# A change to a kernel

A Trainium2 kernel in raw Bass. Each change is traced through the code before it is run; then its result is given, and at the end why.

## The inputs

From the reference program:

~~~python
kernel_name = 'mk_xattn_seq_d1_seqx_r4_2725b1'
~~~

The reference program's inputs, by name, type and shape:

~~~text
x: float32 [32, 256, 256]
ctx_1024: float32 [32, 256, 256]
L0_xattn_W_qkv: float32 [768, 256]
L0_xattn_b_qkv: float32 [768]
L0_xattn_W_o: float32 [256, 256]
L0_xattn_b_o: float32 [256]
L0_xattn_ln_gamma: float32 [256]
L0_xattn_ln_beta: float32 [256]
~~~

## The kernel

This version passes the check below.

~~~python
from contextlib import ExitStack
import concourse.bass as bass
from concourse import mybir
F32 = mybir.dt.float32
F32R = mybir.dt.float32r
ALU = mybir.AluOpType
ACT = mybir.ActivationFunctionType
AX = mybir.AxisListType
P = 128
B = 32
S = 256
D = 256
H = 16
DK = D // H
KT = D // P
GROUPS = 4
GH = H // GROUPS
PAIRS = H // 2
MP = PAIRS // KT
HALF = 64
PARTS = 3 * DK
ROWS = PARTS + 2
EPS = 1e-5
SCALE = 1.0 / DK ** 0.5
BANKS = 3
SHARED = [
    (0, 0, "qk0", 1), (0, 1, "max_turn1", -1), (0, 2, "stack", 0, 6), (0, 3, "stack", 0, 7),
    (1, 0, "qk1", 1), (1, 1, "stack", 1, 0), (1, 2, "out_turn", -2, 0), (1, 2, "out_turn", -2, 1), (1, 3, "stack", 1, 1),
    (2, 0, "v", 0), (2, 1, "max_turn0", 0), (2, 1, "ctx_turn", -2), (2, 2, "stack", 1, 2), (2, 3, "stack", 1, 3),
    (3, 0, "out_proj", -2), (3, 1, "stack", 1, 4), (3, 3, "stack", 1, 5), (3, 3, "nothing", 0),
]
FIRST_SLOT, LAST_SLOT = -1, B + 2
LOOP_FROM, LOOP_TO = 4, B - 4
def live(batch):
    return not isinstance(batch, int) or 0 <= batch < B
def uses_at(g, i):
    return [(k, use) for k, use in enumerate(SHARED) if use[0] == g and use[1] == i]
def last_use(n, k):
    slot, k = n, k - BANKS
    while True:
        if k < 0:
            slot, k = slot - 1, k + len(SHARED)
        if isinstance(slot, int) and slot < FIRST_SLOT:
            return None
        if SHARED[k][2] != "nothing" and live(slot + SHARED[k][3]):
            return slot, SHARED[k]
        k -= BANKS
def wait(eng, sem, value):
    if not isinstance(value, int) or value > 0:
        eng.wait_ge(sem, value)
def slots(eng, slot):
    for n in range(FIRST_SLOT, LOOP_FROM):
        slot(n, n % 2)
    with eng.Fori(LOOP_FROM, LOOP_TO, 2) as n:
        slot(n, 0)
        slot(n + 1, 1)
    for n in range(LOOP_TO, LAST_SLOT + 1):
        slot(n, n % 2)
def xattn_kernel(nc, x_t, c_t, x, w, b_q_k, b_v, rows, select, ident_in, ones_rows_in, out):
    with ExitStack() as ctx:
        def sb(name, shape, dt=F32):
            return ctx.enter_context(nc.sbuf_tensor(name, shape, dt))
        def sem(name):
            return ctx.enter_context(nc.semaphore(name))
        w_raw = sb("w_raw", [P, KT, 4, D])
        w_hi = sb("w_hi", [P, KT, 4, D], F32R)
        w_lo = sb("w_lo", [P, KT, 4, D], F32R)
        sel_raw = sb("sel_raw", [P, 4, MP, P])
        sel = sb("sel", [P, 4, MP, P], F32R)
        bias_qk = sb("bias_qk", [P, 2 * KT])
        bias_v = sb("bias_v", [P, KT])
        bias_v_wide = sb("bias_v_wide", [P, KT, P])
        row_params = sb("row_params", [P, 3, D])
        bias_out = sb("bias_out", [P, D])
        ident = sb("ident", [P, P])
        ones_rows = sb("ones_rows", [P, 1])
        xc_raw = [sb(f"xc_raw{p}", [P, 2, KT, S]) for p in range(2)]
        xc_hi = [sb(f"xc_hi{p}", [P, 2, KT, S], F32R) for p in range(2)]
        xc_lo = [sb(f"xc_lo{p}", [P, 2, KT, S], F32R) for p in range(2)]
        qk_raw = [sb(f"qk_raw{m}", [P, 2, S]) for m in range(KT)]
        qk_hi = [sb(f"qk_hi{m}", [P, 2, S], F32R) for m in range(KT)]
        qk_lo = [sb(f"qk_lo{m}", [P, 2, S], F32R) for m in range(KT)]
        stack = [sb(f"stack{p}", [P, PAIRS, 2, S], F32R) for p in range(2)]
        v_ones = [sb(f"v_ones{p}", [P, KT, H, 2 * DK]) for p in range(2)]
        row_max = sb("row_max", [P, KT, 2, PAIRS])
        neg_max = [sb(f"neg_max{m}", [P, KT, 2, 2, MP]) for m in range(2)]
        neg_max_t = [sb(f"neg_max_t{m}", [4 * MP, S], F32R) for m in range(2)]
        probs = sb("probs", [P, 2 * GH, KT, S])
        ctx_t = [sb(f"ctx_t{p}", [P, GROUPS, S]) for p in range(2)]
        inv_sum = sb("inv_sum", [P, KT, H])
        context = sb("context", [P, KT, D])
        context_hi = sb("context_hi", [P, KT, S], F32R)
        context_lo = sb("context_lo", [P, KT, S], F32R)
        x_in = [sb(f"x_in{p}", [P, KT, D]) for p in range(2)]
        z = [sb(f"z{p}", [P, KT, D]) for p in range(2)]
        stats = sb("stats", [P, KT, 6])
        mean_var = [sb(f"mean_var{p}", [P, KT, 2]) for p in range(2)]
        log_var = sb("log_var", [P, KT])
        rstd = sb("rstd", [P, KT])
        eps_col = sb("eps_col", [P, 1])
        one_col = sb("one_col", [P, 1])
        normed = [sb(f"normed{p}", [P, KT, D]) for p in range(2)]
        max_dram = [nc.dram_tensor(f"max_dram{m}", [2, 2, MP * S], F32).ap() for m in range(2)]
        shared = [ctx.enter_context(nc.psum_tensor(f"shared{k}", [P, 512], F32)) for k in range(BANKS)]
        max_ps = [ctx.enter_context(nc.psum_tensor(f"max_ps{k}", [P, KT, S], F32)) for k in range(2)]
        score_ps = [ctx.enter_context(nc.psum_tensor(f"score_ps{k}", [P, KT, S], F32)) for k in range(2)]
        ctx_ps = ctx.enter_context(nc.psum_tensor("ctx_ps", [P, 512], F32))
        weights_in, consts_in, rows_in = sem("weights_in"), sem("consts_in"), sem("rows_in")
        weights_split, consts_done, ones_set = sem("weights_split"), sem("consts_done"), sem("ones_set")
        bias_prod, bias_out_done = sem("bias_prod"), sem("bias_out_done")
        xc_in = [sem(f"xc_in{p}") for p in range(2)]
        x_in_loaded = [sem(f"x_in_loaded{p}") for p in range(2)]
        xc_hi_done, xc_lo_done = sem("xc_hi_done"), sem("xc_lo_done")
        qk_full, qk_raw_done = sem("qk_full"), sem("qk_raw_done")
        stack_full, stack_done = sem("stack_full"), sem("stack_done")
        v_full, v_done = sem("v_full"), sem("v_done")
        max_t_full = [sem(f"max_t_full{m}") for m in range(2)]
        max_t_done = [sem(f"max_t_done{m}") for m in range(2)]
        out_turn_full, context_done = sem("out_turn_full"), sem("context_done")
        ctx_turn_full, context_lo_done = sem("ctx_turn_full"), sem("context_lo_done")
        out_full, z_done = sem("out_full"), sem("z_done")
        qk_hi_done, qk_lo_done = sem("qk_hi_done"), sem("qk_lo_done")
        max_full, max_done = sem("max_full"), sem("max_done")
        neg_hi_done, neg_lo_done = sem("neg_hi_done"), sem("neg_lo_done")
        max_out = [sem(f"max_out{m}") for m in range(2)]
        max_rows_in = [sem(f"max_rows_in{m}") for m in range(2)]
        score_full, exp_done = sem("score_full"), sem("exp_done")
        ctx_full, ctx_taken = sem("ctx_full"), sem("ctx_taken")
        inv_done, context_hi_done = sem("inv_done"), sem("context_hi_done")
        x_bias_done = sem("x_bias_done")
        stats_done, mean_var_done = sem("stats_done"), sem("mean_var_done")
        log_done, rstd_done = sem("log_done"), sem("rstd_done")
        norm_done, gamma_done, beta_done = sem("norm_done"), sem("gamma_done"), sem("beta_done")
        stored = [sem(f"stored{p}") for p in range(2)]
        block = ctx.enter_context(nc.Block())
        @block.sync
        def _(sp):
            def load_xc(b, par):
                wait(sp, xc_lo_done, 2 * (b - 1))
                sp.dma_start(xc_raw[par][:, 0], x_t[b].rearrange("(k p) s -> p k s", p=P)).then_inc(xc_in[par], 16)
                sp.dma_start(xc_raw[par][:, 1], c_t[b].rearrange("(k p) s -> p k s", p=P)).then_inc(xc_in[par], 16)
            def max_rows(b, par, half):
                wait(sp, max_t_done[half], b + 1)
                sp.dma_start(max_dram[half].rearrange("e a (j s) -> (e a j) s", s=S),
                             neg_max_t[half][:, :].bitcast(F32)).then_inc(max_out[half], 16)
                sp.wait_ge(max_out[half], 16 * (b + 1))
                for side in range(2):
                    row = HALF * side + PARTS
                    sp.dma_start(stack[par][row:row + 2, MP * half:MP * (half + 1), 0, :].bitcast(F32),
                                 max_dram[half][side].rearrange("a (j s) -> a j s", s=S)
                                 ).then_inc(max_rows_in[half], 16)
            def slot(n, par):
                if live(n - 1):
                    max_rows(n - 1, 1 - par, 1)
                if live(n + 3):
                    load_xc(n + 3, 1 - par)
                if live(n - 1):
                    wait(sp, z_done, n - 2)
                    sp.dma_start(x_in[1 - par][:, :, :], x[n - 1].rearrange("(t p) d -> p t d", p=P)
                                 ).then_inc(x_in_loaded[1 - par], 16)
                if live(n - 3):
                    wait(sp, beta_done, n - 2)
                    sp.dma_start(out[n - 3].rearrange("(t p) d -> p t d", p=P), normed[1 - par][:, :, :]
                                 ).then_inc(stored[1 - par], 16)
                if live(n):
                    max_rows(n, par, 0)
            sp.dma_start(w_raw[:, :, :, :], w.rearrange("(k p) a d -> p k a d", p=P)).then_inc(weights_in, 16)
            load_xc(0, 0)
            sp.dma_start(sel_raw[:, :, :, :], select).then_inc(consts_in, 16)
            sp.dma_start(bias_qk[:, :], b_q_k).then_inc(consts_in, 16)
            sp.dma_start(ones_rows[:, :], ones_rows_in).then_inc(consts_in, 16)
            load_xc(1, 1)
            sp.dma_start(bias_v[:, :], b_v).then_inc(rows_in, 16)
            sp.dma_start(row_params[:, :, :], rows.unsqueeze(0).broadcast_to([P, 3, D])).then_inc(rows_in, 16)
            sp.dma_start(ident[:, :], ident_in).then_inc(rows_in, 16)
            slots(sp, slot)
            for p in range(2):
                sp.wait_ge(stored[p], 16 * B // 2)
        @block.tensor
        def _(pe):
            def three_passes(dst, stationary, moving):
                terms = [(a, c, k) for k in range(KT) for a, c in ((0, 0), (1, 0), (0, 1))]
                for t, (a, c, k) in enumerate(terms):
                    mm = nc.tensor.matmul(dst, stationary[a](k), moving[c](k), start=t == 0, stop=t == len(terms) - 1)
                return mm
            def bank_read(n, k):
                last = last_use(n, k)
                if last is None:
                    return
                b, what = last[0] + last[1][3], last[1][2]
                if what in ("qk0", "qk1"):
                    pe.wait_ge(qk_raw_done, 2 * b + int(what[2]) + 1)
                elif what == "stack":
                    pe.wait_ge(stack_done, PAIRS * b + last[1][4] + 1)
                elif what == "v":
                    pe.wait_ge(v_done, b + 1)
                elif what in ("max_turn0", "max_turn1"):
                    pe.wait_ge(max_t_done[int(what[8])], b + 1)
                elif what == "out_turn":
                    pe.wait_ge(context_done, KT * b + last[1][4] + 1)
                elif what == "ctx_turn":
                    pe.wait_ge(context_lo_done, b + 1)
                else:
                    pe.wait_ge(z_done, b + 1)
            def shared_work(k, use, n, par):
                b, what = n + use[3], use[2]
                if what == "nothing" or not live(b):
                    return
                bp = (par + use[3]) % 2
                ps = shared[k % BANKS]
                if what in ("qk0", "qk1"):
                    m = int(what[2])
                    pe.wait_ge(xc_lo_done, 2 * (b + 1))
                    bank_read(n, k)
                    for a in range(2):
                        mm = three_passes(ps[:, a * S:(a + 1) * S],
                                          [lambda kt, a=a, t=t: t[:, kt, a, m * P:(m + 1) * P] for t in (w_hi, w_lo)],
                                          [lambda kt, a=a, t=t: t[bp][:, a, kt, :] for t in (xc_hi, xc_lo)])
                    mm.then_inc(qk_full, 1)
                elif what == "stack":
                    pair = use[4]
                    m, j = divmod(pair, MP)
                    pe.wait_ge(qk_lo_done, 2 * b + m + 1)
                    bank_read(n, k)
                    for a in range(2):
                        nc.tensor.matmul(ps[:, a * S:(a + 1) * S], sel[:, 2 * a, j, :], qk_hi[m][:, a, :],
                                         start=True, stop=False)
                        mm = nc.tensor.matmul(ps[:, a * S:(a + 1) * S], sel[:, 2 * a + 1, j, :], qk_lo[m][:, a, :],
                                              start=False, stop=True)
                    mm.then_inc(stack_full, 1)
                elif what == "v":
                    bank_read(n, k)
                    for t in range(KT):
                        mm = three_passes(ps[:, t * D:(t + 1) * D],
                                          [lambda kt, t=t, u=u: u[bp][:, 1, kt, t * P:(t + 1) * P] for u in (xc_hi, xc_lo)],
                                          [lambda kt, u=u: u[:, kt, 2, :] for u in (w_hi, w_lo)])
                    mm.then_inc(v_full, 1)
                elif what in ("max_turn0", "max_turn1"):
                    half = int(what[8])
                    pe.wait_ge(neg_lo_done, 2 * b + half + 1)
                    bank_read(n, k)
                    for t in range(KT):
                        mm = nc.tensor.transpose(ps[0:4 * MP, t * P:(t + 1) * P],
                                                 neg_max[half][:, t].rearrange("p e a j -> p (e a j)"), ident[:, :])
                    mm.then_inc(max_t_full[half], 1)
                elif what == "out_turn":
                    t = use[4]
                    pe.wait_ge(ctx_taken, GROUPS * (b + 1))
                    bank_read(n, k)
                    for g in range(GROUPS):
                        mm = nc.tensor.transpose(ps[:, g * P:(g + 1) * P], ctx_t[bp][:, g, t * P:(t + 1) * P], ident[:, :])
                    mm.then_inc(out_turn_full, 1)
                elif what == "ctx_turn":
                    pe.wait_ge(context_done, KT * (b + 1))
                    bank_read(n, k)
                    for k2 in range(KT):
                        for t in range(KT):
                            mm = nc.tensor.transpose(ps[:, k2 * S + t * P:k2 * S + (t + 1) * P],
                                                     context[:, t, k2 * P:(k2 + 1) * P], ident[:, :])
                    mm.then_inc(ctx_turn_full, 1)
                else:
                    pe.wait_ge(context_lo_done, b + 1)
                    bank_read(n, k)
                    for t in range(KT):
                        mm = three_passes(ps[:, t * D:(t + 1) * D],
                                          [lambda kt, t=t, u=u: u[:, kt, t * P:(t + 1) * P] for u in (context_hi, context_lo)],
                                          [lambda kt, u=u: u[:, kt, 3, :] for u in (w_hi, w_lo)])
                    mm.then_inc(out_full, 1)
            def slot(n, par):
                for g in range(GROUPS):
                    for i in range(GH):
                        c, pair, base = GH * g + i, 2 * g + i // 2, HALF * (i % 2)
                        if live(n):
                            if i % 2 == 0:
                                pe.wait_ge(stack_done, PAIRS * n + pair + 1)
                            wait(pe, max_done, H * n + c - 1)
                            for t in range(KT):
                                mm = nc.tensor.matmul(max_ps[c % 2][:, t, :],
                                                      stack[par][base:base + PARTS, pair, 0, t * P:(t + 1) * P],
                                                      stack[par][base:base + PARTS, pair, 1, :], start=True, stop=True)
                            mm.then_inc(max_full, 1)
                        if live(n - 1):
                            if g % 2 == 0 and i == 0:
                                pe.wait_ge(max_rows_in[g // 2], 32 * n)
                            wait(pe, exp_done, H * (n - 1) + c - 1)
                            for t in range(KT):
                                mm = nc.tensor.matmul(score_ps[c % 2][:, t, :],
                                                      stack[1 - par][base:base + ROWS, pair, 1, t * P:(t + 1) * P],
                                                      stack[1 - par][base:base + ROWS, pair, 0, :], start=True, stop=True)
                            mm.then_inc(score_full, 1)
                        if i == 1:
                            b, vg, bp = (n - 2, GROUPS - 1, par) if g == 0 else (n - 1, g - 1, 1 - par)
                            if live(b):
                                group = GROUPS * b + vg
                                pe.wait_ge(exp_done, GH * (group + 1))
                                pe.wait_ge(v_done, b + 1)
                                wait(pe, ctx_taken, group)
                                for t in range(KT):
                                    for j in range(GH):
                                        mm = nc.tensor.matmul(ctx_ps[32 * j:32 * j + 32, 0:S],
                                                              v_ones[bp][:, t, GH * vg + j, :],
                                                              probs[:, GH * (vg % 2) + j, t, :],
                                                              start=t == 0, stop=t == KT - 1)
                                mm.then_inc(ctx_full, 1)
                        for k, use in uses_at(g, i):
                            shared_work(k, use, n, par)
            pe.wait_ge(weights_split, 2)
            pe.wait_ge(consts_done, 2)
            for kt in range(KT):
                mm = nc.tensor.matmul(ctx_ps[:, 0:D], bias_v_wide[:, kt, :], w_raw[:, kt, 3, :],
                                      start=kt == 0, stop=kt == KT - 1)
            mm.then_inc(bias_prod, 1)
            slots(pe, slot)
        @block.scalar
        def _(act):
            def shared_read(k, use, n, par):
                b, what = n + use[3], use[2]
                if not live(b) or what in ("out_turn", "out_proj", "nothing"):
                    return
                bp = (par + use[3]) % 2
                ps = shared[k % BANKS]
                if what in ("qk0", "qk1"):
                    m = int(what[2])
                    act.wait_ge(qk_full, 2 * b + m + 1)
                    wait(act, qk_lo_done, 2 * b + m - 1)
                    nc.scalar.activation(qk_raw[m][:, 0, :], ps[:, 0:S], ACT.Identity, bias=bias_qk[:, 2 * m:2 * m + 1])
                    nc.scalar.activation(qk_raw[m][:, 1, :], ps[:, S:2 * S], ACT.Identity,
                                         bias=bias_qk[:, 2 * m + 1:2 * m + 2]).then_inc(qk_raw_done, 1)
                elif what == "stack":
                    act.wait_ge(stack_full, PAIRS * b + use[4] + 1)
                    nc.scalar.activation(stack[bp][:, use[4], :, :].rearrange("p a s -> p (a s)"), ps[:, :], ACT.Identity,
                                         bias=ones_rows[:, 0:1]).then_inc(stack_done, 1)
                elif what == "v":
                    act.wait_ge(v_full, b + 1)
                    nc.scalar.copy(v_ones[bp][:, :, :, 0:DK].rearrange("p t h d -> p (t h) d"),
                                   ps[:, :].rearrange("p (h d) -> p h d", d=DK)).then_inc(v_done, 1)
                elif what in ("max_turn0", "max_turn1"):
                    half = int(what[8])
                    act.wait_ge(max_t_full[half], b + 1)
                    wait(act, max_out[half], 16 * b)
                    nc.scalar.copy(neg_max_t[half][:, :], ps[0:4 * MP, 0:S]).then_inc(max_t_done[half], 1)
                else:
                    act.wait_ge(ctx_turn_full, b + 1)
                    nc.scalar.copy(context_hi[:, :, :].rearrange("p k s -> p (k s)"), ps[:, :]).then_inc(context_hi_done, 1)
            def slot(n, par):
                for g in range(GROUPS):
                    for i in range(GH):
                        c = GH * g + i
                        if live(n - 1):
                            act.wait_ge(score_full, H * (n - 1) + c + 1)
                            nc.scalar.activation(probs[:, GH * (g % 2) + i, :, :], score_ps[c % 2][:, :, :], ACT.Exp,
                                                 scale=SCALE).then_inc(exp_done, 1)
                        for k, use in uses_at(g, i):
                            shared_read(k, use, n, par)
                        if i == 2:
                            b, vg, bp = (n - 2, GROUPS - 1, par) if g == 0 else (n - 1, g - 1, 1 - par)
                            if live(b):
                                act.wait_ge(ctx_full, GROUPS * b + vg + 1)
                                nc.scalar.copy(ctx_t[bp][:, vg, :], ctx_ps[:, 0:S]).then_inc(ctx_taken, 1)
                        if (g, i) == (0, 1) and live(n - 3):
                            act.wait_ge(mean_var_done, KT * (n - 2))
                            wait(act, norm_done, KT * (n - 3))
                            nc.scalar.activation(log_var[:, :], mean_var[1 - par][:, :, 1], ACT.Ln,
                                                 bias=eps_col[:, 0:1]).then_inc(log_done, 1)
                            act.wait_ge(log_done, n - 2)
                            nc.scalar.activation(rstd[:, :], log_var[:, :], ACT.Exp, scale=-0.5).then_inc(rstd_done, 1)
            nc.scalar.preload_act_table_set("natural_log_exp_and_others")
            act.wait_ge(consts_in, 48)
            act.wait_ge(ones_set, 3)
            slots(act, slot)
        @block.vector
        def _(dve):
            def negate(n, half):
                hi, lo = neg_max[half][:, :, :, 0, :], neg_max[half][:, :, :, 1, :]
                top = row_max[:, :, :, MP * half:MP * (half + 1)]
                dve.wait_ge(max_done, H * n + H // 2 * (half + 1))
                nc.vector.tensor_scalar(hi.bitcast(F32R), top, -1.0, None, ALU.mult).then_inc(neg_hi_done, 1)
                dve.wait_ge(neg_hi_done, 2 * n + half + 1)
                nc.vector.scalar_tensor_tensor(out=lo, in0=top, scalar=-1.0, in1=hi, op0=ALU.mult,
                                               op1=ALU.subtract).then_inc(neg_lo_done, 1)
            def divide(b, bank_of):
                for t in range(KT):
                    dve.wait_ge(out_turn_full, KT * b + t + 1)
                    heads = shared[bank_of[t]][:, :].rearrange("p (h c) -> p h c", c=2 * DK)
                    nc.vector.reciprocal(inv_sum[:, t, :], heads[:, :, DK]).then_inc(inv_done, 1)
                for t in range(KT):
                    heads = shared[bank_of[t]][:, :].rearrange("p (h c) -> p h c", c=2 * DK)
                    dve.wait_ge(inv_done, KT * b + t + 1)
                    nc.vector.tensor_tensor(context[:, t, :].rearrange("p (h d) -> p h d", d=DK), heads[:, :, 0:DK],
                                            inv_sum[:, t, :].unsqueeze(2).broadcast_to([P, H, DK]),
                                            ALU.mult).then_inc(context_done, 1)
            banks = {use[2:]: k % BANKS for k, use in enumerate(SHARED)}
            def slot(n, par):
                for g in range(GROUPS):
                    for i in range(GH):
                        c = GH * g + i
                        if (g, i) == (3, 2) and live(n - 2):
                            dve.wait_ge(stats_done, KT * (n - 1))
                        if live(n):
                            dve.wait_ge(max_full, H * n + c + 1)
                            nc.vector.tensor_reduce(row_max[:, :, i % 2, 2 * g + i // 2], max_ps[c % 2][:, :, :], AX.X,
                                                    ALU.max).then_inc(max_done, 1)
                            if (g, i) in ((1, 3), (3, 3)):
                                negate(n, g // 2)
                        b = n - 2
                        if not live(b):
                            continue
                        if (g, i) == (1, 2):
                            divide(b, [banks["out_turn", -2, t] for t in range(KT)])
                        elif (g, i) == (2, 2):
                            dve.wait_ge(context_hi_done, b + 1)
                            nc.vector.tensor_tensor(context_lo[:, :, :].rearrange("p k s -> p (k s)"),
                                                    shared[banks["ctx_turn", -2]][:, :],
                                                    context_hi[:, :, :].rearrange("p k s -> p (k s)"),
                                                    ALU.subtract).then_inc(context_lo_done, 1)
                        elif (g, i) == (3, 1):
                            dve.wait_ge(out_full, b + 1)
                            dve.wait_ge(x_bias_done, b + 1)
                            wait(dve, norm_done, KT * (b - 1))
                            nc.vector.tensor_tensor(z[par][:, :, :].rearrange("p t d -> p (t d)"),
                                                    shared[banks["out_proj", -2]][:, :],
                                                    x_in[par][:, :, :].rearrange("p t d -> p (t d)"),
                                                    ALU.add).then_inc(z_done, 1)
                            dve.wait_ge(z_done, b + 1)
                            for t in range(KT):
                                nc.vector.bn_stats(stats[:, t, :], z[par][:, t, :]).then_inc(stats_done, 1)
                        elif (g, i) == (3, 2):
                            for t in range(KT):
                                nc.vector.bn_aggr(mean_var[par][:, t, :], stats[:, t, :]).then_inc(mean_var_done, 1)
            dve.wait_ge(weights_in, 16)
            nc.vector.tensor_copy(w_hi[:, :, :, :], w_raw[:, :, :, :]).then_inc(weights_split, 1)
            dve.wait_ge(weights_split, 1)
            nc.vector.tensor_tensor(w_lo[:, :, :, :], w_raw[:, :, :, :], w_hi[:, :, :, :],
                                    ALU.subtract).then_inc(weights_split, 1)
            dve.wait_ge(consts_in, 48)
            nc.vector.tensor_copy(sel[:, :, :, :], sel_raw[:, :, :, :]).then_inc(consts_done, 1)
            dve.wait_ge(rows_in, 48)
            nc.vector.tensor_copy(bias_v_wide[:, :, :], bias_v[:, :].unsqueeze(2).broadcast_to([P, KT, P])
                                  ).then_inc(consts_done, 1)
            dve.wait_ge(bias_prod, 1)
            nc.vector.tensor_tensor(bias_out[:, :], ctx_ps[:, 0:D], row_params[:, 0, :],
                                    ALU.add).then_inc(bias_out_done, 1)
            slots(dve, slot)
        @block.gpsimd
        def _(pool):
            def split_xc(b, bp, a):
                wait(pool, xc_in[bp], 16 * (b - bp) + 32)
                if a == 1:
                    wait(pool, v_full, b - 1)
                nc.gpsimd.tensor_tensor(xc_hi[bp][:, a], xc_raw[bp][:, a],
                                        one_col[:, :].unsqueeze(2).broadcast_to([P, KT, S]),
                                        ALU.mult).then_inc(xc_hi_done, 1)
                pool.wait_ge(xc_hi_done, 2 * b + a + 1)
                nc.gpsimd.tensor_tensor(xc_lo[bp][:, a], xc_raw[bp][:, a], xc_hi[bp][:, a],
                                        ALU.subtract).then_inc(xc_lo_done, 1)
            def split_qk(b, m):
                wait(pool, qk_raw_done, 2 * b + m + 1)
                nc.gpsimd.tensor_tensor(qk_hi[m][:, :, :], qk_raw[m][:, :, :],
                                        one_col[:, :].unsqueeze(2).broadcast_to([P, 2, S]),
                                        ALU.mult).then_inc(qk_hi_done, 1)
                pool.wait_ge(qk_hi_done, 2 * b + m + 1)
                nc.gpsimd.tensor_tensor(qk_lo[m][:, :, :], qk_raw[m][:, :, :], qk_hi[m][:, :, :],
                                        ALU.subtract).then_inc(qk_lo_done, 1)
            def slot(n, par):
                if live(n + 1):
                    split_qk(n + 1, 0)
                if live(n - 2):
                    pool.wait_ge(x_in_loaded[par], 8 * (n - 2 - par) + 16)
                    nc.gpsimd.tensor_tensor(x_in[par][:, :, :], x_in[par][:, :, :],
                                            bias_out[:, :].unsqueeze(1).broadcast_to([P, KT, D]),
                                            ALU.add).then_inc(x_bias_done, 1)
                if live(n + 2):
                    split_xc(n + 2, par, 0)
                if live(n - 3):
                    pool.wait_ge(rstd_done, n - 2)
                    wait(pool, stored[1 - par], 8 * (n - 3 - (1 - par)))
                if live(n + 1):
                    split_qk(n + 1, 1)
                if live(n - 3):
                    b, bp = n - 3, 1 - par
                    for t in range(KT):
                        nc.gpsimd.tensor_scalar(normed[bp][:, t, :], z[bp][:, t, :], mean_var[bp][:, t, 0:1],
                                                rstd[:, t:t + 1], ALU.subtract, ALU.mult).then_inc(norm_done, 1)
                    pool.wait_ge(norm_done, KT * (b + 1))
                    nc.gpsimd.tensor_tensor(normed[bp][:, :, :], normed[bp][:, :, :],
                                            row_params[:, 1, :].unsqueeze(1).broadcast_to([P, KT, D]),
                                            ALU.mult).then_inc(gamma_done, 1)
                    pool.wait_ge(gamma_done, b + 1)
                    nc.gpsimd.tensor_tensor(normed[bp][:, :, :], normed[bp][:, :, :],
                                            row_params[:, 2, :].unsqueeze(1).broadcast_to([P, KT, D]),
                                            ALU.add).then_inc(beta_done, 1)
                if live(n + 2):
                    split_xc(n + 2, par, 1)
            for p in range(2):
                nc.gpsimd.memset(v_ones[p][:, :, :, :], 1.0).then_inc(ones_set, 1)
            nc.gpsimd.memset(eps_col[:, :], EPS).then_inc(ones_set, 1)
            nc.gpsimd.memset(one_col[:, :], 1.0).then_inc(ones_set, 1)
            pool.wait_ge(ones_set, 4)
            for a in range(2):
                split_xc(0, 0, a)
            pool.wait_ge(bias_out_done, 1)
            slots(pool, slot)
def kernel(x, ctx_1024, L0_xattn_W_qkv, L0_xattn_b_qkv, L0_xattn_W_o, L0_xattn_b_o, L0_xattn_ln_gamma, L0_xattn_ln_beta):
    import numpy as np
    from concourse import bacc
    from concourse.bass_utils import run_bass_kernel_spmd
    x, c = np.asarray(x), np.asarray(ctx_1024)
    w_qkv, w_o = np.asarray(L0_xattn_W_qkv), np.asarray(L0_xattn_W_o)
    b_qkv = np.asarray(L0_xattn_b_qkv)
    order = np.arange(D).reshape(KT, MP, 2, DK).transpose(0, 2, 1, 3).reshape(D)
    w = np.stack([w_qkv[:D][order].T, w_qkv[D:2 * D][order].T, w_qkv[2 * D:].T, w_o.T], axis=1)
    b_q_k = np.stack([b_qkv[a * D:(a + 1) * D][order][m * P:(m + 1) * P] for m in range(KT) for a in range(2)], axis=1)
    select = np.zeros((P, 4, MP, P), np.float32)
    for kind, places in enumerate(((0, 2), (1,), (0, 1), (2,))):
        for side in range(2):
            for j in range(MP):
                for place in places:
                    for d in range(DK):
                        select[HALF * side + DK * j + d, kind, j, HALF * side + DK * place + d] = 1
    ones_rows = np.zeros((P, 1), np.float32)
    for side in range(2):
        ones_rows[HALF * side + PARTS:HALF * side + ROWS] = 1
    arrays = {
        "x_t": x.transpose(0, 2, 1), "c_t": c.transpose(0, 2, 1), "x": x, "w": w, "b_q_k": b_q_k, "b_v": b_qkv[2 * D:].reshape(KT, P).T,
        "rows": np.stack([np.asarray(L0_xattn_b_o), np.asarray(L0_xattn_ln_gamma), np.asarray(L0_xattn_ln_beta)]),
        "select": select, "ident": np.eye(P, dtype=np.float32), "ones_rows": ones_rows,
    }
    arrays = {f"in_{name}": np.ascontiguousarray(a) for name, a in arrays.items()}
    nc = bacc.Bacc("TRN2", target_bir_lowering=False, num_devices=1)
    args = [nc.dram_tensor(name, a.shape, mybir.dt.from_np(a.dtype), kind="ExternalInput").ap() for name, a in arrays.items()]
    args.append(nc.dram_tensor("out", (B, S, D), F32, kind="ExternalOutput").ap())
    xattn_kernel(nc, *args)
    return run_bass_kernel_spmd(nc, [arrays], core_ids=[0]).results[0]["out"]
~~~

## The check

Each version is built for the chip and then run in the instruction-level simulator with its race detector on. The run must end, and the outputs must be finite and agree with the reference within bounds. A version can fail by a data race, a semaphore race, a deadlock, NaN or inf, wrong values, a read of memory that it has not written, or a refusal by the build. The simulator fills memory that was never written with NaN and refuses most reads of bytes that still belong to an earlier tile.

## Change 1, to the kernel above

~~~diff
--- before.py
+++ after.py
@@ -65,8 +65,8 @@
         w_raw = sb("w_raw", [P, KT, 4, D])
         w_hi = sb("w_hi", [P, KT, 4, D], F32R)
         w_lo = sb("w_lo", [P, KT, 4, D], F32R)
-        sel_raw = sb("sel_raw", [P, 4, MP, P])
-        sel = sb("sel", [P, 4, MP, P], F32R)
+        sel_raw = sb("sel_raw", [P, 2, 2, 2, P])
+        sel = sb("sel", [P, 2, 2, 2, P], F32R)
         bias_qk = sb("bias_qk", [P, 2 * KT])
         bias_v = sb("bias_v", [P, KT])
         bias_v_wide = sb("bias_v_wide", [P, KT, P])
@@ -78,8 +78,7 @@
         xc_hi = [sb(f"xc_hi{p}", [P, 2, KT, S], F32R) for p in range(2)]
         xc_lo = [sb(f"xc_lo{p}", [P, 2, KT, S], F32R) for p in range(2)]
         qk_raw = [sb(f"qk_raw{m}", [P, 2, S]) for m in range(KT)]
-        qk_hi = [sb(f"qk_hi{m}", [P, 2, S], F32R) for m in range(KT)]
-        qk_lo = [sb(f"qk_lo{m}", [P, 2, S], F32R) for m in range(KT)]
+        qk_parts = [[sb(f"qk_parts{m}{f}", [P, 2, S], F32R) for f in range(2)] for m in range(KT)]
         stack = [sb(f"stack{p}", [P, PAIRS, 2, S], F32R) for p in range(2)]
         v_ones = [sb(f"v_ones{p}", [P, KT, H, 2 * DK]) for p in range(2)]
         row_max = sb("row_max", [P, KT, 2, PAIRS])
@@ -166,7 +165,7 @@
                     max_rows(n, par, 0)
             sp.dma_start(w_raw[:, :, :, :], w.rearrange("(k p) a d -> p k a d", p=P)).then_inc(weights_in, 16)
             load_xc(0, 0)
-            sp.dma_start(sel_raw[:, :, :, :], select).then_inc(consts_in, 16)
+            sp.dma_start(sel_raw[:, :, :, :, :], select).then_inc(consts_in, 16)
             sp.dma_start(bias_qk[:, :], b_q_k).then_inc(consts_in, 16)
             sp.dma_start(ones_rows[:, :], ones_rows_in).then_inc(consts_in, 16)
             load_xc(1, 1)
@@ -219,14 +218,12 @@
                     mm.then_inc(qk_full, 1)
                 elif what == "stack":
                     pair = use[4]
-                    m, j = divmod(pair, MP)
-                    pe.wait_ge(qk_lo_done, 2 * b + m + 1)
+                    m, f, j = pair // MP, pair // 2 % 2, pair % 2
+                    pe.wait_ge(qk_lo_done, 4 * b + 2 * m + f + 1)
                     bank_read(n, k)
                     for a in range(2):
-                        nc.tensor.matmul(ps[:, a * S:(a + 1) * S], sel[:, 2 * a, j, :], qk_hi[m][:, a, :],
-                                         start=True, stop=False)
-                        mm = nc.tensor.matmul(ps[:, a * S:(a + 1) * S], sel[:, 2 * a + 1, j, :], qk_lo[m][:, a, :],
-                                              start=False, stop=True)
+                        mm = nc.tensor.matmul(ps[:, a * S:(a + 1) * S], sel[:, f, a, j, :], qk_parts[m][f][:, a, :],
+                                              start=True, stop=True)
                     mm.then_inc(stack_full, 1)
                 elif what == "v":
                     bank_read(n, k)
@@ -315,18 +312,11 @@
         def _(act):
             def shared_read(k, use, n, par):
                 b, what = n + use[3], use[2]
-                if not live(b) or what in ("out_turn", "out_proj", "nothing"):
+                if not live(b) or what in ("qk0", "qk1", "out_turn", "out_proj", "nothing"):
                     return
                 bp = (par + use[3]) % 2
                 ps = shared[k % BANKS]
-                if what in ("qk0", "qk1"):
-                    m = int(what[2])
-                    act.wait_ge(qk_full, 2 * b + m + 1)
-                    wait(act, qk_lo_done, 2 * b + m - 1)
-                    nc.scalar.activation(qk_raw[m][:, 0, :], ps[:, 0:S], ACT.Identity, bias=bias_qk[:, 2 * m:2 * m + 1])
-                    nc.scalar.activation(qk_raw[m][:, 1, :], ps[:, S:2 * S], ACT.Identity,
-                                         bias=bias_qk[:, 2 * m + 1:2 * m + 2]).then_inc(qk_raw_done, 1)
-                elif what == "stack":
+                if what == "stack":
                     act.wait_ge(stack_full, PAIRS * b + use[4] + 1)
                     nc.scalar.activation(stack[bp][:, use[4], :, :].rearrange("p a s -> p (a s)"), ps[:, :], ACT.Identity,
                                          bias=ones_rows[:, 0:1]).then_inc(stack_done, 1)
@@ -342,6 +332,12 @@
                 else:
                     act.wait_ge(ctx_turn_full, b + 1)
                     nc.scalar.copy(context_hi[:, :, :].rearrange("p k s -> p (k s)"), ps[:, :]).then_inc(context_hi_done, 1)
+            def split_qk_hi(b, m):
+                for f in range(2):
+                    rows = slice(HALF * f, HALF * (f + 1))
+                    if f == 0:
+                        act.wait_ge(qk_raw_done, 2 * b + m + 1)
+                    nc.scalar.copy(qk_parts[m][f][rows, :, :], qk_raw[m][rows, :, :]).then_inc(qk_hi_done, 1)
             def slot(n, par):
                 for g in range(GROUPS):
                     for i in range(GH):
@@ -352,6 +348,8 @@
                                                  scale=SCALE).then_inc(exp_done, 1)
                         for k, use in uses_at(g, i):
                             shared_read(k, use, n, par)
+                        if g < KT and i == 1 and live(n + 1):
+                            split_qk_hi(n + 1, g)
                         if i == 2:
                             b, vg, bp = (n - 2, GROUPS - 1, par) if g == 0 else (n - 1, g - 1, 1 - par)
                             if live(b):
@@ -402,6 +400,12 @@
                                                     ALU.max).then_inc(max_done, 1)
                             if (g, i) in ((1, 3), (3, 3)):
                                 negate(n, g // 2)
+                        if g < KT and i == 0 and live(n + 1):
+                            dve.wait_ge(qk_full, 2 * (n + 1) + g + 1)
+                            nc.vector.tensor_tensor(qk_raw[g][:, :, :],
+                                                    shared[banks[f"qk{g}", 1]][:, :].rearrange("p (a s) -> p a s", s=S),
+                                                    bias_qk[:, 2 * g:2 * g + 2].unsqueeze(2).broadcast_to([P, 2, S]),
+                                                    ALU.add).then_inc(qk_raw_done, 1)
                         b = n - 2
                         if not live(b):
                             continue
@@ -433,7 +437,7 @@
             nc.vector.tensor_tensor(w_lo[:, :, :, :], w_raw[:, :, :, :], w_hi[:, :, :, :],
                                     ALU.subtract).then_inc(weights_split, 1)
             dve.wait_ge(consts_in, 48)
-            nc.vector.tensor_copy(sel[:, :, :, :], sel_raw[:, :, :, :]).then_inc(consts_done, 1)
+            nc.vector.tensor_copy(sel[:, :, :, :, :], sel_raw[:, :, :, :, :]).then_inc(consts_done, 1)
             dve.wait_ge(rows_in, 48)
             nc.vector.tensor_copy(bias_v_wide[:, :, :], bias_v[:, :].unsqueeze(2).broadcast_to([P, KT, P])
                                   ).then_inc(consts_done, 1)
@@ -454,13 +458,11 @@
                 nc.gpsimd.tensor_tensor(xc_lo[bp][:, a], xc_raw[bp][:, a], xc_hi[bp][:, a],
                                         ALU.subtract).then_inc(xc_lo_done, 1)
             def split_qk(b, m):
-                wait(pool, qk_raw_done, 2 * b + m + 1)
-                nc.gpsimd.tensor_tensor(qk_hi[m][:, :, :], qk_raw[m][:, :, :],
-                                        one_col[:, :].unsqueeze(2).broadcast_to([P, 2, S]),
-                                        ALU.mult).then_inc(qk_hi_done, 1)
-                pool.wait_ge(qk_hi_done, 2 * b + m + 1)
-                nc.gpsimd.tensor_tensor(qk_lo[m][:, :, :], qk_raw[m][:, :, :], qk_hi[m][:, :, :],
-                                        ALU.subtract).then_inc(qk_lo_done, 1)
+                for f in range(2):
+                    rows, others = slice(HALF * f, HALF * (f + 1)), slice(HALF * (1 - f), HALF * (2 - f))
+                    wait(pool, qk_hi_done, 4 * b + 2 * m + f + 1)
+                    nc.gpsimd.tensor_tensor(qk_parts[m][f][others, :, :], qk_raw[m][rows, :, :],
+                                            qk_parts[m][f][rows, :, :], ALU.subtract).then_inc(qk_lo_done, 1)
             def slot(n, par):
                 if live(n + 1):
                     split_qk(n + 1, 0)
@@ -507,16 +509,18 @@
     x, c = np.asarray(x), np.asarray(ctx_1024)
     w_qkv, w_o = np.asarray(L0_xattn_W_qkv), np.asarray(L0_xattn_W_o)
     b_qkv = np.asarray(L0_xattn_b_qkv)
-    order = np.arange(D).reshape(KT, MP, 2, DK).transpose(0, 2, 1, 3).reshape(D)
-    w = np.stack([w_qkv[:D][order].T, w_qkv[D:2 * D][order].T, w_qkv[2 * D:].T, w_o.T], axis=1)
-    b_q_k = np.stack([b_qkv[a * D:(a + 1) * D][order][m * P:(m + 1) * P] for m in range(KT) for a in range(2)], axis=1)
-    select = np.zeros((P, 4, MP, P), np.float32)
-    for kind, places in enumerate(((0, 2), (1,), (0, 1), (2,))):
-        for side in range(2):
-            for j in range(MP):
-                for place in places:
+    w = np.stack([w_qkv[:D].T, w_qkv[D:2 * D].T, w_qkv[2 * D:].T, w_o.T], axis=1)
+    b_q_k = np.stack([b_qkv[a * D:(a + 1) * D][m * P:(m + 1) * P] for m in range(KT) for a in range(2)], axis=1)
+    select = np.zeros((P, 2, 2, 2, P), np.float32)
+    for a, (hi_places, lo_place) in enumerate((((0, 2), 1), ((0, 1), 2))):
+        for f in range(2):
+            for j in range(2):
+                for side in range(2):
                     for d in range(DK):
-                        select[HALF * side + DK * j + d, kind, j, HALF * side + DK * place + d] = 1
+                        feature = 2 * DK * j + DK * side + d
+                        for place in hi_places:
+                            select[HALF * f + feature, f, a, j, HALF * side + DK * place + d] = 1
+                        select[HALF * (1 - f) + feature, f, a, j, HALF * side + DK * lo_place + d] = 1
     ones_rows = np.zeros((P, 1), np.float32)
     for side in range(2):
         ones_rows[HALF * side + PARTS:HALF * side + ROWS] = 1
~~~

### Trace

1. Hunks in order.
- `sel_raw`, `sel` become `[P, 2, 2, 2, P]`; `qk_hi`/`qk_lo` become four `qk_parts[m][f]`, F32R, `[P, 2, S]`.
- The `select` DMA gets five indices.
- PE "stack": one matmul per `a`, indices `m, f, j`, wait `qk_lo_done >= 4b+2m+f+1`.
- ACT loses the "qk" evacuation with its waits on `qk_full` and `qk_lo_done`; it gains `split_qk_hi` at `i == 1`, `g < 2`.
- DVE gains the bias add from the shared bank into `qk_raw[g]` at `i == 0`, incrementing `qk_raw_done`.
- The DVE `sel` copy gets five indices.
- Pool `split_qk` becomes two subtracts into `others`, waiting on `qk_hi_done`.
- Host: `order` is dropped, `select` is rebuilt.

2. Space. `sel_raw` and `sel` shrink from 8 KiB to 4 KiB each per partition. Four 2 KiB buffers replace four 2 KiB buffers. The total falls.

3. Values. Tile m, partition p holds feature 128m+p. In `qk_parts[m][f]`, half f holds hi of raw half f, and the other half holds lo of the same features. For pair = 4m+2f+j, `feature = 32j+16side+d` gives head 8m+4f+2j+side = 2·pair+side. That is the head `c = 4g+i` with `pair = 2g+i//2` and side `i%2`. Q places are hi, lo, hi and K places are hi, hi, lo, so the product is hh+lh+hl. `bias_qk` columns 2g, 2g+1 are q and k of tile g. The arithmetic matches the reference layout.

4. Operands. The DVE add has one PSUM input and one SBUF input, and the Trainium skill, page "PSUM — Partial Sum Buffer", allows one PSUM tensor input. The pool subtract reads both inputs at `rows` (start 0 or 64, equal) and writes 64 partitions away. The Trainium skill does not say whether a GpSimd output may start on another partition than its inputs, so a refusal remains possible and unproven.

5. Banks. `qk0` is k=0, bank 0; `qk1` is k=4, bank 1; both agree with `banks[f"qk{g}", 1]`. PE reuse goes through `bank_read`, `qk_raw_done >= 2b+m+1`, still one increment per (b, m), now from DVE. DVE first reads `bias_qk` after `dve.wait_ge(consts_in, 48)`. Both accesses are closed by those lines.

6. Counts. `qk_hi_done` and `qk_lo_done` each rise four per batch. For b=0: m=0 gives 1, 2 and m=1 gives 3, 4; for b=31, m=1, f=1 the value is 128 = 4·31+2+1+1. PE pair 3 of b=1 waits for 4+0+1+1 = 6, pair 4 for 7. Each semaphore has one incrementing engine in a fixed order, so each wait names one increment.

7. Removed wait. Old: `wait(act, qk_lo_done, 2 * b + m - 1)` guarded the overwrite of `qk_raw[m]` against the pool's read for b-1. DVE now writes `qk_raw[g]` after `qk_full` alone. Is the read by pool and ACT of batch n ordered before the write for n+1?
- m=0, slot n: PE issues `qk0` for n+1 after pairs 2, 3 of batch n (slot n-1, (2,2), (2,3)), which waited `qk_lo_done >= 4n+2`. That covers both pool reads for m=0, and through `qk_hi_done` both ACT reads.
- m=1: `qk1` at (1,0) of slot n follows pair 6 of batch n at (0,2), which waited `qk_lo_done >= 4n+4`.
The chain pool → PE wait → `qk_full` → DVE orders both cases.

8. Overwrite of `qk_parts[m][f]` for batch n+1 against PE's stack reads for batch n.
- ACT: `qk_raw_done >= 2(n+1)+m+1` follows `qk_full` from the `qk{m}` matmul. For m=0 the readers were in slot n-1; for m=1 they are pairs 4, 5 (slot n-1) and 6, 7 at (0,2), (0,3) of slot n, all before (1,0). The Trainium skill, page "PSUM — Partial Sum Buffer", states that matmuls complete in program order, so `qk_full` covers them.
- Pool: it waits on `qk_hi_done` from that ACT copy and inherits the order.
- ACT's write of `rows` against the pool's earlier read of it is covered by step 7's chain.
The f=1 copy has no wait of its own but follows the f=0 wait in ACT's FIFO queue.

9. Does the pool's new dependence on ACT form a cycle? Pool order in slot n: split_qk(n+1,0), x bias, split_xc(n+2,0), wait `rstd_done >= n-2`, split_qk(n+1,1), norm(n-3), split_xc(n+2,1).
- split_qk(n+1,0) needs ACT at (0,1). Before it ACT needs `score_full` c=0, 1 and `max_turn1` of n-1, which needs `neg_lo_done` from DVE slot n-1 and `max_out[1] >= 16(n-1)` from an earlier SP slot. None of these needs pool slot n.
- `split_qk_hi` precedes the Ln block at (0,1), which waits `norm_done >= 2(n-3)`, from pool slot n-1.
- split_qk(n+1,1) needs ACT at (1,1). Before `split_qk_hi` there, ACT reads stack pair 0 of n+1, which needs `qk_lo_done >= 4(n+1)+1`, the pool's first item of the slot. It also needs DVE (1,0), and DVE before that waits only on `max_full` and `qk_full`.
- PE before (1,0): pairs 6, 7 of batch n need `qk_lo_done >= 4n+4`, from pool slot n-1. `xc_lo_done >= 2(n+2)` comes from the end of pool slot n-1, whose `v_full >= n` came from PE slot n-1.
Every wait points back to an earlier item.

10. PE waits that pass through DVE's new position. `bank_read` after `qk0`: the next bank 0 use is k=3 at (0,3), needing DVE (0,0). After `qk1`: k=7, `out_turn` t=1 at (1,2), needing DVE (1,0). DVE at (g,0) first needs the max matmul of (g,0), issued before `qk{g}`, and `qk{g}`'s own `bank_read` points at ACT or DVE work from earlier positions: k=4 back to k=1 `max_t_done`, k=0 back to k=15 of the previous slot. `max_done >= 16n+c-1` on PE lags two heads, so DVE's stall at `qk_full` blocks nothing that `qk{g}` needs.

11. Edge slots. Slot -1: PE `qk0` b=0 waits `xc_lo_done >= 2` (prologue); DVE `qk_full >= 1`; ACT `qk_raw_done >= 1`; pool `qk_hi_done >= 1, 2`; pool reaches its slots after `bias_out_done`, which DVE gives in its prologue. m=1 follows with 2, 2, 3, 4. All 128 partitions of `qk_parts[m][f]` are written before PE's wait for f passes: `rows` by ACT, `others` by pool. Slot 31 has n+1 not live on all four engines, and pairs 6, 7 of b=31 wait for 128, supplied in slot 30.

12. Neighbours. The DVE add reads a shared bank that ACT no longer touches for that use, so ACT and DVE do not meet on it in that use. Adjacent DVE instructions use `max_ps` and `row_max`, disjoint from `qk_raw`. The two pool subtracts use different buffers and disjoint halves of `qk_raw`. The next pool instructions touch `x_in`, `xc_*` or `normed`.

13. Weighing. No race, cycle or wrong index was found. The riskiest new access is the DVE write of `qk_raw[1]` without the old wait, closed by `pe.wait_ge(qk_lo_done, 4 * b + 2 * m + f + 1)` for pair 6 followed by `dve.wait_ge(qk_full, ...)`. The open risk is a refusal of the partition-shifted pool output in step 4. The forecast is a pass.

Verdict before the run: it passes the check (chance of passing: 75 in 100).

### Result

The version failed with a data race.

~~~text
RaceCondition: Serialization hazard (Pool instruction with Q7 core 0 reading SBUF partitions 64-79 then Pool instruction with Q7 core 4 reading SBUF partitions 64-79): the earlier instruction is Pool instruction #15 and engine Pool is only synchronized with Pool instructions through #13 when the current instruction issues; two Q7 cores both reading, or both writing, the same 16 SBUF partitions at the same time can corrupt data and hang the Pool engine (seen on trn2 hardware). Make the Pool engine wait for the earlier instruction's completion before it issues the current one.
Earlier instruction:
I-4888 :  PL TensorTensor wait:S[qk_hi_done]>=2 out=[dt.float32r@qk_parts01_set:[[512, 64], [1, 512]]] in=[dt.float32@qk_raw0_set+32768:[[512, 64], [1, 512]], dt.float32r@qk_parts01_set+32768:[[512, 64], [1, 512]]] op=AluOpType.subtract  update:S[qk_lo_done]++1
Current instruction:
I-4890 :  PL TensorTensor wait:S[xc_in1]>=32 out=[dt.float32r@xc_hi1_set:[[1024, 128], [1, 512]]] in=[dt.float32@xc_raw1_set:[[1024, 128], [1, 512]], dt.float32@one_col_set:[[1, 128], [0, 2], [0, 256]]] op=AluOpType.mult  update:S[xc_hi_done]++1
~~~

## Trying a fix

The earlier instruction is the `f == 1` subtract of `split_qk(0, 0)`. Its inputs start at partition 64, so Q7 core 0 reads partitions 64-79. The current one, `xc_hi` of `split_xc(1, 1, 0)`, starts at 0, so core 4 reads them. Its wait, `xc_in1 >= 32`, orders only DMAs, leaving #15 possibly running. The half-height operands of the new `split_qk` set this off. The reverse slip exists too: before `split_qk(n + 1, 1)`, the full-height `split_xc(n + 2, par, 0)`, or the `x_in` add in slot 30, may still run, while `f == 0` writes partitions 64-127 with cores 0-3. A repair can wait for completion on both sides; own-engine waits on existing counters do this. The two subtracts themselves assign each operand group to the same core.

~~~diff
--- before.py
+++ after.py
@@ -458,4 +458,5 @@
                 nc.gpsimd.tensor_tensor(xc_lo[bp][:, a], xc_raw[bp][:, a], xc_hi[bp][:, a],
                                         ALU.subtract).then_inc(xc_lo_done, 1)
+                pool.wait_ge(xc_lo_done, 2 * b + a + 1)
             def split_qk(b, m):
                 for f in range(2):
@@ -464,4 +465,5 @@
                     nc.gpsimd.tensor_tensor(qk_parts[m][f][others, :, :], qk_raw[m][rows, :, :],
                                             qk_parts[m][f][rows, :, :], ALU.subtract).then_inc(qk_lo_done, 1)
+                pool.wait_ge(qk_lo_done, 4 * b + 2 * m + 2)
             def slot(n, par):
                 if live(n + 1):
@@ -472,4 +474,5 @@
                                             bias_out[:, :].unsqueeze(1).broadcast_to([P, KT, D]),
                                             ALU.add).then_inc(x_bias_done, 1)
+                    pool.wait_ge(x_bias_done, n - 1)
                 if live(n + 2):
                     split_xc(n + 2, par, 0)
~~~

After each subtract pair Pool waits for `4 * b + 2 * m + 2`, the count the second subtract supplies. Before each pair, the last full-height instruction has been awaited through `xc_lo_done` or `x_bias_done`; for b=n-2 the latter reaches n-1. All three counters rise only on Pool, from work already issued, so no cycle can form, and no space is added. A wrong value or another fault hidden behind this early stop remains possible, but a pass is likely. Chance of passing: 85 in 100.

The patched version passed the check.

The passing run confirms that the new waits remove the reported hazard without a deadlock or wrong values; it was not run on a chip. The patch cures the fault and adds more order than needed. The `a == 1` wait repeats an order that reached `split_qk` through `qk_full`, and only slot 30 rests on the `x_bias_done` wait. No hunk was tested alone.

## Why change 1 failed

The deciding rule comes from the message: two Q7 cores must not both read, or both write, the same 16 partitions at once, even in different tensors. The Trainium skill, "GPSIMD Engine Reference", says that consecutive Pool instructions are no barrier between cores. In the original kernel `split_xc` followed `split_qk` just as unguarded, but every Pool operand started at partition 0, so no two cores met. The message reports corruption and hangs seen on trn2; this kernel was not run on a chip.

The trace in hindsight. Step 12 closed the Pool neighbours with "The next pool instructions touch `x_in`, `xc_*` or `normed`". It assumed that disjoint buffers make consecutive Pool instructions safe, and never mapped partitions to Q7 cores.

Step 4 found the right instruction ("writes 64 partitions away") but tested it only for a refusal, and passed over the skill's statement that cores run ahead into the next instruction. The refusal feared in steps 4 and 13 did not occur: the patched version keeps the shifted Pool output and passes.

Step 11 walked slot -1 without listing the `split_xc` that follows `split_qk(0, 0)`. The counts in steps 2, 6 and 7 recount correctly. Step 13 found no race only because step 12 had missed this one; its forecast of a pass is false, and the riskiest new accesses were the Pool operands that start at partition 64, not the DVE write of `qk_raw[1]`.

To carry over. When a change gives a GpSimd instruction operands that start on another partition than those of Pool instructions that may run beside it, map each operand to Q7 cores. Then check, before and after that instruction, that Pool waits for the earlier instruction's completion, directly or through a chain of other engines' waits, wherever two cores would both read, or both write, the same partitions, whatever tensors are involved.
